# First version of a fused layer kernel: layernorm, selective-scan block and 64-expert top-8 MoE interleaved across five engines with hand-written semaphores

A Trainium2 kernel in raw Bass, reviewed for correctness before it was run.

## The reference

~~~python
import numpy as np
import jax
import jax.numpy as jnp
def _softmax(x, axis=-1):
    return jax.nn.softmax(x, axis=axis)
def _gelu(x):
    return jax.nn.gelu(x, approximate=True)
def _silu(x):
    return jax.nn.silu(x)
def _sigmoid(x):
    return jax.nn.sigmoid(x)
def _layernorm(x, axis=-1, eps=1e-05):
    m = jnp.mean(x, axis=axis, keepdims=True)
    v = jnp.var(x, axis=axis, keepdims=True)
    return (x - m) / jnp.sqrt(v + eps)
def _scatter_add(tgt, idx, src, axis=0):
    return tgt.at[idx].add(src)
def _segment_sum(src, seg, n):
    return jax.ops.segment_sum(src, seg, n)
kernel_name = 'mk_prb_d1_jaxref_r8_5eaeaf'
def setup_inputs(seed: int=0):
    np.random.seed(seed)
    _w = jnp.asarray
    def _L0_attn_setup():
        import jax, jax.numpy as jnp
        import numpy as np
        B, L, D_MODEL = (2, 128, 256)
        D_INNER, D_STATE, D_CONV, DT_RANK = (512, 16, 4, 128)
        def _scan_op(c1, c2):
            a1, b1 = c1
            a2, b2 = c2
            return (a1 * a2, a2 * b1 + b2)
        key = jax.random.key(seed)
        ks = jax.random.split(key, 12)
        s_in = 1.0 / np.sqrt(D_MODEL)
        s_xp = 1.0 / np.sqrt(D_INNER)
        hidden_states = jax.random.normal(ks[0], (B, L, D_MODEL), dtype=jnp.float32)
        in_proj_w = jax.random.uniform(ks[1], (2 * D_INNER, D_MODEL), minval=-s_in, maxval=s_in)
        conv_w = jax.random.uniform(ks[2], (D_INNER, D_CONV), minval=-0.5, maxval=0.5)
        conv_b = jax.random.uniform(ks[3], (D_INNER,), minval=-0.5, maxval=0.5)
        x_proj_w = jax.random.uniform(ks[4], (DT_RANK + 2 * D_STATE, D_INNER), minval=-s_xp, maxval=s_xp)
        dt_std = DT_RANK ** (-0.5)
        dt_proj_w = jax.random.uniform(ks[5], (D_INNER, DT_RANK), minval=-dt_std, maxval=dt_std)
        dt = jnp.exp(jax.random.uniform(ks[6], (D_INNER,)) * (np.log(0.1) - np.log(0.001)) + np.log(0.001))
        dt = jnp.clip(dt, 0.0001)
        dt_proj_b = dt + jnp.log(-jnp.expm1(-dt))
        A_log = jnp.log(jnp.tile(jnp.arange(1, D_STATE + 1, dtype=jnp.float32), (D_INNER, 1)))
        D = jnp.ones((D_INNER,), dtype=jnp.float32)
        out_proj_w = jax.random.uniform(ks[7], (D_MODEL, D_INNER), minval=-s_xp, maxval=s_xp)
        return {'hidden_states': hidden_states, 'in_proj_w': in_proj_w, 'conv_w': conv_w, 'conv_b': conv_b, 'x_proj_w': x_proj_w, 'dt_proj_w': dt_proj_w, 'dt_proj_b': dt_proj_b, 'A_log': A_log, 'D': D, 'out_proj_w': out_proj_w}
    _L0_attn_in = _L0_attn_setup()
    def _L0_ffn_setup():
        import jax, jax.numpy as jnp
        import numpy as np
        NUM_EXPERTS = 64
        TOP_K = 8
        HIDDEN = 256
        INTER = 128
        key = jax.random.key(seed)
        k1, k2, k3, k4 = jax.random.split(key, 4)
        scale = 1.0 / np.sqrt(HIDDEN)
        hidden_states = jax.random.normal(k1, (4, 256, HIDDEN), dtype=jnp.float32)
        gate_w = jax.random.normal(k2, (NUM_EXPERTS, HIDDEN), dtype=jnp.float32) * scale
        w13 = jax.random.normal(k3, (NUM_EXPERTS, 2 * INTER, HIDDEN), dtype=jnp.float32) * scale
        w2 = jax.random.normal(k4, (NUM_EXPERTS, HIDDEN, INTER), dtype=jnp.float32) * (1.0 / np.sqrt(INTER))
        return {'hidden_states': hidden_states, 'gate_w': gate_w, 'w13': w13, 'w2': w2}
    _L0_ffn_in = _L0_ffn_setup()
    _d = {'L0_attn_hidden_states': _L0_attn_in['hidden_states'], 'L0_attn_in_proj_w': _L0_attn_in['in_proj_w'], 'L0_attn_conv_w': _L0_attn_in['conv_w'], 'L0_attn_conv_b': _L0_attn_in['conv_b'], 'L0_attn_x_proj_w': _L0_attn_in['x_proj_w'], 'L0_attn_dt_proj_w': _L0_attn_in['dt_proj_w'], 'L0_attn_dt_proj_b': _L0_attn_in['dt_proj_b'], 'L0_attn_A_log': _L0_attn_in['A_log'], 'L0_attn_D': _L0_attn_in['D'], 'L0_attn_out_proj_w': _L0_attn_in['out_proj_w'], 'L0_ffn_gate_w': _L0_ffn_in['gate_w'], 'L0_ffn_w13': _L0_ffn_in['w13'], 'L0_ffn_w2': _L0_ffn_in['w2']}
    _x0 = _d['L0_attn_hidden_states']
    _d['L0_attn_hidden_states'] = jax.random.normal(jax.random.fold_in(jax.random.key(seed), 1), (2, 512, 256), dtype=_x0.dtype)
    del _x0
    return _d
def reference(L0_attn_hidden_states, L0_attn_in_proj_w, L0_attn_conv_w, L0_attn_conv_b, L0_attn_x_proj_w, L0_attn_dt_proj_w, L0_attn_dt_proj_b, L0_attn_A_log, L0_attn_D, L0_attn_out_proj_w, L0_ffn_gate_w, L0_ffn_w13, L0_ffn_w2):
    def _L0_attn_ref(hidden_states, in_proj_w, conv_w, conv_b, x_proj_w, dt_proj_w, dt_proj_b, A_log, D, out_proj_w):
        import jax, jax.numpy as jnp
        import numpy as np
        B, L, D_MODEL = (2, 128, 256)
        D_INNER, D_STATE, D_CONV, DT_RANK = (512, 16, 4, 128)
        def _scan_op(c1, c2):
            a1, b1 = c1
            a2, b2 = c2
            return (a1 * a2, a2 * b1 + b2)
        d_inner = conv_w.shape[0]
        d_conv = conv_w.shape[1]
        d_state = A_log.shape[1]
        dt_rank = dt_proj_w.shape[1]
        xz = jnp.einsum('bld,ed->ble', hidden_states, in_proj_w)
        x, z = jnp.split(xz, 2, axis=-1)
        x_t = x.transpose(0, 2, 1)
        kern = conv_w[:, None, :]
        x_c = jax.lax.conv_general_dilated(x_t, kern, window_strides=(1,), padding=[(d_conv - 1, 0)], feature_group_count=d_inner)
        x = (x_c + conv_b[None, :, None]).transpose(0, 2, 1)
        x = jax.nn.silu(x)
        x_dbl = jnp.einsum('bld,ed->ble', x, x_proj_w)
        dt = x_dbl[..., :dt_rank]
        Bm = x_dbl[..., dt_rank:dt_rank + d_state]
        Cm = x_dbl[..., dt_rank + d_state:]
        dt = jnp.einsum('blr,dr->bld', dt, dt_proj_w) + dt_proj_b
        dt = jax.nn.softplus(dt + dt_proj_b)
        A = -jnp.exp(A_log)
        deltaA = jnp.exp(dt[..., None] * A)
        deltaB_u = dt[..., None] * Bm[:, :, None, :] * x[..., None]
        _, states = jax.lax.associative_scan(_scan_op, (deltaA, deltaB_u), axis=1)
        y = jnp.sum(states * Cm[:, :, None, :], axis=-1) + x * D
        y = y * z
        return jnp.einsum('bld,ed->ble', y, out_proj_w)
    def _L0_ffn_ref(hidden_states, gate_w, w13, w2):
        import jax, jax.numpy as jnp
        import numpy as np
        NUM_EXPERTS = 64
        TOP_K = 8
        HIDDEN = 256
        INTER = 128
        orig_shape = hidden_states.shape
        x = hidden_states.reshape(-1, HIDDEN)
        logits = jnp.einsum('th,eh->te', x, gate_w)
        probs = jax.nn.softmax(logits, axis=-1)
        topk_w, topk_idx = jax.lax.top_k(probs, TOP_K)
        combine = (jax.nn.one_hot(topk_idx, NUM_EXPERTS, dtype=x.dtype) * topk_w[..., None]).sum(axis=1)
        def step(acc, inp):
            w13_e, w2_e, c = inp
            g = x @ w13_e[:INTER].T
            u = x @ w13_e[INTER:].T
            h = jax.nn.silu(g) * u
            o = h @ w2_e.T
            return (acc + c[:, None] * o, None)
        out0 = jnp.zeros_like(x)
        out, _ = jax.lax.scan(step, out0, (w13, w2, combine.T))
        return out.reshape(orig_shape)
    x = L0_attn_hidden_states
    xn = _layernorm(x, axis=-1)
    x = x + _L0_attn_ref(xn, L0_attn_in_proj_w, L0_attn_conv_w, L0_attn_conv_b, L0_attn_x_proj_w, L0_attn_dt_proj_w, L0_attn_dt_proj_b, L0_attn_A_log, L0_attn_D, L0_attn_out_proj_w) + _L0_ffn_ref(xn, L0_ffn_gate_w, L0_ffn_w13, L0_ffn_w2)
    return x
_drawn_inputs = setup_inputs
def setup_inputs(seed=0):
    import zlib
    import numpy as np
    out = dict(_drawn_inputs(seed))
    spreads = {'L0_attn_D': (1.0, 0.6)}
    factors = {'L0_attn_x_proj_w': 8.0,
     'L0_attn_dt_proj_w': 8.0,
     'L0_attn_dt_proj_b': 8.0,
     'L0_attn_A_log': 8.0}
    for name, (base, spread) in spreads.items():
        noise = np.random.default_rng([zlib.crc32(name.encode()), seed]).standard_normal(out[name].shape)
        drawn = base * np.exp(spread * noise) if base else spread * noise
        out[name] = jnp.asarray(drawn.astype(out[name].dtype))
    for name, factor in factors.items():
        out[name] = (out[name] * factor).astype(out[name].dtype)
    return out
~~~

## The kernel

A first version; none has passed the check yet.

The kernel computes a layernorm, then adds a Mamba-style block and a routed mixture of experts to the residual. Tokens are sorted on chip into 128-row expert tiles: selected experts are counted by scans, each token row is scattered to its slot in DRAM, and each tile's expert weights are fetched by a loaded index. One 128-step software pipeline runs one scan unit and one expert tile per step, with every engine looping on its own and meeting the others only through counting semaphores. Large buffers are reused between phases to fit SBUF, and the tail applies z, projects out, gathers the expert rows and adds the residual.

~~~python
from contextlib import ExitStack
import concourse.bass as bass
from concourse import mybir
F32 = mybir.dt.float32
I32 = mybir.dt.int32
U32 = mybir.dt.uint32
ALU = mybir.AluOpType
ACT = mybir.ActivationFunctionType
AX = mybir.AxisListType
P = 128
B, L, DM = 2, 512, 256
DI, NS, DC, R = 512, 16, 4, 128
E, K, INTER = 64, 8, 128
T = B * L
NT = T // P
KD = DM // P
DT = DI // P
G = B * DT
UNITS = G * NS
TILES = T * K // P + E
WCOL = KD * 2 * INTER + DM
EPS = 1e-5
C = 2
ATANH = (1.0, 0.33333158, 0.20012427, 0.13980709, 0.14087329)
CW, CB, DTB, DSKIP, ALOG, NPAR = 0, DC, DC + 1, DC + 2, DC + 3, DC + 3 + NS
assert UNITS == TILES == P and L == 512 and DM == 2 * P and 2 * INTER == DM
def program(nc, x, w_in, par, w_x, w_dt, w_out, w_gate, w_moe, out, bc_dram, slot_x, slot_y):
    with ExitStack() as ctx:
        def sb(name, shape, dt=F32):
            return ctx.enter_context(nc.sbuf_tensor(name, shape, dt))
        def sem(name):
            return ctx.enter_context(nc.semaphore(name))
        x_sb = sb("x_sb", [P, NT, DM])
        xT = sb("xT", [P, KD, T])
        win = sb("win", [P, KD, 2 * DI])
        xpad = sb("xpad", [P, B, DT, L + DC - 1])
        u = sb("u", [P, B, DT, L])
        dt_sb = sb("dt_sb", [P, G, L])
        dtu = sb("dtu", [P, G, L])
        bc = sb("bc", [P, NS, 2, L])
        wring = sb("wring", [P, 4, WCOL])
        prob = sb("prob", [P, NT, E])
        mask = sb("mask", [P, NT, E])
        key = sb("key", [P, NT, E])
        dbu = sb("dbu", [P, 2, L])
        hc = sb("hc", [P, 2, L])
        wx = sb("wx", [P, DT, R + 2 * NS])
        wdt = sb("wdt", [P, DI])
        wout = sb("wout", [P, DT, DM])
        wgate = sb("wgate", [P, KD, E])
        ident = sb("ident", [P, P])
        ones = sb("ones", [P, P])
        tri = sb("tri", [E, E])
        thr = sb("thr", [E, 8])
        tau = sb("tau", [E, TILES])
        pars = sb("pars", [P, DT, NPAR])
        a_neg = sb("a_neg", [P, G, NS])
        a_pos = sb("a_pos", [P, DT, NS])
        d_col = sb("d_col", [P, G, 1])
        dtb2 = sb("dtb2", [P, DT, 1])
        stats = sb("stats", [P, NT, 6])
        mv = sb("mv", [P, NT, 2])
        ve = sb("ve", [P, NT])
        sd = sb("sd", [P, NT])
        rstd = sb("rstd", [P, NT])
        mx = sb("mx", [P, NT])
        sm = sb("sm", [P, NT])
        rs = sb("rs", [P, NT])
        m8 = sb("m8", [P, NT, K])
        k8 = sb("k8", [P, NT, K])
        c8 = sb("c8", [P, NT, K])
        slot = sb("slot", [P, NT * K], U32)
        slot1 = sb("slot1", [P, NT * K], U32)
        n_tile = sb("n_tile", [E, 1])
        n_junk = sb("n_junk", [E, 8])
        base = sb("base", [E, 1])
        upto = sb("upto", [E, 1])
        tile_e = sb("tile_e", [1, TILES], I32)
        xg = sb("xg", [P, 2, 2, DM])
        xTs = sb("xTs", [P, 2, DM])
        th = sb("th", [P, 2, INTER])
        gt = sb("gt", [P, INTER])
        hh = sb("hh", [P, 2, INTER])
        ysb = sb("ysb", [P, 2, 2, DM])
        PS = [ctx.enter_context(nc.psum_tensor(f"bank{i}", [P, 512], F32)) for i in range(8)]
        zeros = bc[:, 0:2].rearrange("p a b l -> p (a b l)")
        cum = wring[0:E].rearrange("p a b -> p (a b)")[:, 0:T]
        cmp = wring[0:E].rearrange("p a b -> p (a b)")[:, T:T + TILES]
        bcs = dbu
        dtr = hc
        sp_s = xpad[:].rearrange("p b d l -> p (b d l)")[:, 0:G * L].rearrange("p (g l) -> p g l", g=G)
        sp_w = dtu
        sp_p = win[:, :, 0:DI]
        u_g = u[:].rearrange("p b d l -> p (b d) l")
        rows = bc[:].rearrange("p n c l -> p (n c l)").rearrange("p (t k d) -> p t k d", t=NT, k=K)
        match = sp_s.rearrange("p g l -> p (g l)").rearrange("p (t k e) -> p t k e", t=NT, k=K)
        Y_ACC = PS[0]
        DA = [PS[1], PS[2]]
        H = [PS[3], PS[4]]
        XT = [PS[5][:, 0:DM], PS[5][:, DM:2 * DM]]
        GU = [PS[6][:, 0:DM], PS[6][:, DM:2 * DM]]
        YT = [PS[7][:, 0:DM], PS[7][:, DM:2 * DM]]
        ld_x, ld_x1, ld_gate, ld_in, ld_par, ld_wx, ld_wdt, ld_wout = map(
            sem, "ld_x ld_x1 ld_gate ld_in ld_par ld_wx ld_wdt ld_wout".split())
        consts, zset = sem("consts"), sem("zset")
        zeroed = sem("zeroed")
        ln, sd_ready = sem("ln"), sem("sd_ready")
        xt_ps, xt_ready = sem("xt_ps"), sem("xt_ready")
        pe_r, rt, ac_r = sem("pe_r"), sem("rt"), sem("ac_r")
        in_ps, in_ready = sem("in_ps"), sem("in_ready")
        conv, u_ready = sem("conv"), sem("u_ready")
        bc_ps, bc_row, bc_st, bc_ld, bc_ld1 = map(sem, "bc_ps bc_row bc_st bc_ld bc_ld1".split())
        dr_ps, dr_ready = sem("dr_ps"), sem("dr_ready")
        dt_ps, dt_abs, dt_max = sem("dt_ps"), sem("dt_abs"), sem("dt_max")
        sp_a, sp_v, a_exp, small = sem("sp_a"), sem("sp_v"), sem("a_exp"), sem("small")
        scat, ld_res = sem("scat"), sem("ld_res")
        dA_ok, dbu_ok, scan_ok, hc_ok, acc_ok, y_out = map(
            sem, "dA_ok dbu_ok scan_ok hc_ok acc_ok y_out".split())
        xg_ld = [sem("xg_ld0"), sem("xg_ld1")]
        w_ld = [sem(f"w_ld{i}") for i in range(4)]
        y_st = [sem("y_st0"), sem("y_st1")]
        t_ok, xc_ok, gu_ok, th_ok, gt_ok, hh_ok, ye_ok, yc_ok = map(
            sem, "t_ok xc_ok gu_ok th_ok gt_ok hh_ok ye_ok yc_ok".split())
        tick = sem("tick")
        g_ld = [sem(f"g_ld{i}") for i in range(NT)]
        z_ps, z_ok, o_ps, cmb, o_st, c8_ok = map(sem, "z_ps z_ok o_ps cmb o_st c8_ok".split())
        x_t = x.rearrange("(t p) d -> p t d", p=P)
        out_t = out.rearrange("(t p) d -> p t d", p=P)
        slot_x_t = slot_x.rearrange("(i j p) d -> i p j d", j=2, p=P)
        slot_y_t = slot_y.rearrange("(i j p) d -> i p j d", j=2, p=P)
        bc_v = bc_dram.rearrange("(c n) (b l) -> b c n l", c=2, b=B)
        CONSTS = 8
        RT_SUB, RT_PROB, RT_MAX, RT_REP, RT_MASK = 2, 5, 5 + NT, 5 + 2 * NT, 6 + 2 * NT
        RT_CUM0, RT_CUM, RT_NT, RT_BASE, RT_UPTO, RT_POS, RT_CMP, RT_KEY = range(RT_MASK + 1, RT_MASK + 9)
        RT_K8 = RT_KEY + NT
        RT_SLOT, RT_SLOT1, RT_TILE = RT_K8 + 1, RT_K8 + 2, RT_K8 + 3
        block = ctx.enter_context(nc.Block())
        @block.sync
        def _(sp):
            sp.dma_start(x_sb[:, 0:NT // 2], x_t[:, 0:NT // 2]).then_inc(ld_x, 16)
            sp.dma_start(x_sb[:, NT // 2:NT], x_t[:, NT // 2:NT]).then_inc(ld_x1, 16)
            sp.dma_start(wgate[:], w_gate.rearrange("(k p) e -> p k e", p=P)).then_inc(ld_gate, 16)
            sp.dma_start(win[:], w_in.rearrange("(k p) e -> p k e", p=P)).then_inc(ld_in, 16)
            sp.dma_start(pars[:], par.rearrange("(t p) n -> p t n", p=P)).then_inc(ld_par, 16)
            sp.dma_start(wx[:], w_x.rearrange("(t p) n -> p t n", p=P)).then_inc(ld_wx, 16)
            sp.dma_start(wdt[:], w_dt).then_inc(ld_wdt, 16)
            sp.dma_start(wout[:], w_out.rearrange("(t p) n -> p t n", p=P)).then_inc(ld_wout, 16)
            sp.wait_ge(bc_row, B)
            sp.dma_start(bc_dram, bcs[0:2 * NS].rearrange("p b l -> p (b l)")).then_inc(bc_st, 16)
            sp.wait_ge(bc_st, 16)
            sp.wait_ge(zeroed, 256)
            sp.wait_ge(rt, RT_CUM)
            def spread(b, q, done):
                for c in range(2):
                    sp.dma_start(bc[:, 4 * q:4 * q + 4, c], bc_v[b, c, 4 * q:4 * q + 4].partition_broadcast(P)).then_inc(done, 16)
            for q in range(NS // 4):
                spread(0, q, bc_ld)
            sp.wait_ge(rt, RT_TILE)
            def load_w(s, j, wait=None):
                e = sp.value_load(tile_e[0:1, bass.ds(s, 1)], min_val=0, max_val=E - 1)
                if wait is not None:
                    sp.wait_ge(ye_ok, wait)
                sp.dma_start(wring[:, j], w_moe[bass.ds(e, 1)].rearrange("a p n -> p (a n)")).then_inc(w_ld[j], 16)
            def load_x(i, j):
                sp.dma_start(xg[:, j], slot_x_t[bass.ds(i, 1)].rearrange("a p j d -> p (a j) d")).then_inc(xg_ld[j], 16)
            def store_y(i, j):
                sp.dma_start(slot_y_t[bass.ds(i, 1)].rearrange("a p j d -> p (a j) d"), ysb[:, j]).then_inc(y_st[j], 16)
            for j in range(2):
                sp.sem_inc(y_st[j], 16)
            for j in range(3):
                load_w(j, j)
            sp.wait_ge(scat, 16 * NT * K)
            load_x(0, 0)
            load_x(1, 1)
            sp.dma_start(x_sb[:], x_t).then_inc(ld_res, 16)
            def quad(Q, last=False):
                load_w(4 * Q + 3, 3, 4 * Q + 2)
                if not last:
                    sp.wait_ge(t_ok, 4 * Q + 2)
                    load_x(2 * Q + 2, 0)
                    load_w(4 * Q + 4, 0, 4 * Q + 3)
                sp.wait_ge(yc_ok, 4 * Q + 2 + C)
                store_y(2 * Q, 0)
                if not last:
                    load_w(4 * Q + 5, 1, 4 * Q + 4)
                    sp.wait_ge(t_ok, 4 * Q + 4)
                    load_x(2 * Q + 3, 1)
                    load_w(4 * Q + 6, 2, 4 * Q + 5)
                sp.wait_ge(yc_ok, 4 * Q + 4 + C)
                store_y(2 * Q + 1, 1)
            GQ = NS // 4
            with sp.Fori(0, (DT - 1) * GQ) as Q:
                quad(Q)
            for q in range(GQ):
                quad((DT - 1) * GQ + q)
                sp.wait_ge(hc_ok, ((DT - 1) * GQ + q + 1) * 4 + C)
                sp.wait_ge(dbu_ok, ((DT - 1) * GQ + q + 1) * 4)
                spread(1, q, bc_ld1)
            with sp.Fori(DT * GQ, G * GQ - 1) as Q:
                quad(Q)
            quad(G * GQ - 1, last=True)
            for t in range(NT):
                sp.wait_ge(cmb, (K + 2) * (t + 1))
                sp.dma_start(out_t[:, t], x_sb[:, t]).then_inc(o_st, 16)
            sp.wait_ge(o_st, 16 * NT)
        @block.gpsimd
        def _(pool):
            nc.gpsimd.memset(zeros, 0.0).then_inc(zset, 1)
            nc.gpsimd.memset(ones[:], 1.0).then_inc(consts, 1)
            nc.gpsimd.memset(xpad[:, :, :, 0:DC - 1], 0.0).then_inc(consts, 1)
            nc.gpsimd.iota(thr[:], [[P, 8]], base=0, channel_multiplier=0,
                           allow_small_or_imprecise_dtypes=True).then_inc(consts, 1)
            nc.gpsimd.iota(tau[:], [[1, TILES]], base=0, channel_multiplier=0,
                           allow_small_or_imprecise_dtypes=True).then_inc(consts, 1)
            nc.gpsimd.memset(hh[:, 1], 0.0).then_inc(consts, 1)
            nc.gpsimd.memset(wring[:, 3, KD * 2 * INTER:], 0.0).then_inc(consts, 1)
            pool.wait_ge(consts, 6)
            nc.gpsimd.affine_select(out=ident[:], in_=ones[:], compare_op=ALU.is_equal, fill=0.0, base=0,
                                    pattern=[[-1, P]], channel_multiplier=1).then_inc(consts, 1)
            nc.gpsimd.affine_select(out=tri[:], in_=ones[0:E, 0:E], compare_op=ALU.is_gt, fill=0.0, base=0,
                                    pattern=[[1, E]], channel_multiplier=-1).then_inc(consts, 1)
            pool.wait_ge(rt, RT_SLOT)
            pool.wait_ge(zeroed, 256)
            for t in range(NT):
                for k in range(K):
                    pool.indirect_dma_start(
                        slot_x, bass.IndirectOffsetOnAxis(ap=slot[:, t * K + k:t * K + k + 1], axis=0),
                        x_sb[:, t, :], None).then_inc(scat, 16)
            pool.wait_ge(sp_v, 8 * G // 2)
            pool.wait_ge(bc_ld, 2 * 16 * (NS // 4))
            def group(g):
                with pool.Fori(0, NS // 2) as q:
                    for j in range(2):
                        s = g * NS + q * 2 + j
                        pool.wait_ge(scan_ok, s + C - 1)
                        pool.sem_inc(tick, 1)
                        nc.gpsimd.tensor_tensor(
                            dbu[:, j], dtu[:, bass.ds(g, 1)].rearrange("p a l -> p (a l)"),
                            bc[:, bass.ds(q * 2 + j, 1), 0].rearrange("p a l -> p (a l)"), ALU.mult).then_inc(dbu_ok, 1)
            with pool.Fori(0, DT) as g:
                group(g)
            pool.wait_ge(bc_ld1, 2 * 16 * (NS // 4))
            with pool.Fori(DT, G) as g:
                group(g)
            pool.wait_ge(y_st[0], 16 * (TILES // 4) + 16)
            pool.wait_ge(y_st[1], 16 * (TILES // 4) + 16)
            pool.wait_ge(hc_ok, UNITS + C)
            pool.wait_ge(dbu_ok, UNITS)
            for t in range(NT):
                for k in range(K):
                    pool.indirect_dma_start(
                        rows[:, t, k, :], None, slot_y,
                        bass.IndirectOffsetOnAxis(ap=slot1[:, t * K + k:t * K + k + 1], axis=0)).then_inc(g_ld[t], 16)
        @block.vector
        def _(dve):
            for t in range(NT):
                if t % (NT // 2) == 0:
                    dve.wait_ge([ld_x, ld_x1][t // (NT // 2)], 16)
                nc.vector.bn_stats(stats[:, t], x_sb[:, t]).then_inc(ln, 1)
            dve.wait_ge(ln, NT)
            for t in range(NT):
                nc.vector.bn_aggr(mv[:, t], stats[:, t]).then_inc(ln, 1)
            dve.wait_ge(ln, 2 * NT)
            nc.vector.tensor_scalar(ve[:], mv[:, :, 1], EPS, None, ALU.add).then_inc(ln, 1)
            dve.wait_ge(sd_ready, 1)
            nc.vector.reciprocal(rstd[:], sd[:]).then_inc(ln, 1)
            dve.wait_ge(ln, 2 * NT + 2)
            for t in range(NT):
                nc.vector.tensor_scalar(x_sb[:, t], x_sb[:, t], mv[:, t, 0:1], rstd[:, t:t + 1],
                                        ALU.subtract, ALU.mult).then_inc(ln, 1)
            for h in range(2):
                dve.wait_ge(xt_ps, 2 * h + 1)
                nc.vector.tensor_copy(xT[:, 0, h * 512:(h + 1) * 512], PS[2 * h][:]).then_inc(xt_ready, 1)
            logit = PS[4][:].rearrange("p (t e) -> p t e", t=NT)
            dve.wait_ge(pe_r, 1)
            nc.vector.tensor_reduce(mx[:], logit, AX.X, ALU.max).then_inc(rt, 1)
            dve.wait_ge(rt, 1)
            nc.vector.tensor_tensor(prob[:], logit, mx[:].unsqueeze(2).broadcast_to([P, NT, E]), ALU.subtract).then_inc(rt, 1)
            dve.wait_ge(ac_r, 1)
            nc.vector.tensor_reduce(sm[:], prob[:], AX.X, ALU.add).then_inc(rt, 1)
            dve.wait_ge(rt, 3)
            nc.vector.reciprocal(rs[:], sm[:]).then_inc(rt, 1)
            dve.wait_ge(rt, 4)
            nc.vector.tensor_tensor(prob[:], prob[:], rs[:].unsqueeze(2).broadcast_to([P, NT, E]), ALU.mult).then_inc(rt, 1)
            dve.wait_ge(rt, RT_PROB)
            for t in range(NT):
                nc.vector.max(m8[:, t], prob[:, t]).then_inc(rt, 1)
            dve.wait_ge(rt, RT_MAX)
            for t in range(NT):
                nc.vector.match_replace(mask[:, t], m8[:, t], prob[:, t], -1.0).then_inc(rt, 1)
            dve.wait_ge(rt, RT_REP)
            nc.vector.tensor_scalar(mask[:], mask[:], 0.0, None, ALU.is_lt).then_inc(rt, 1)
            def conv_block(d):
                dve.wait_ge(in_ready, 2 * d + 2)
                tap = lambda j: pars[:, d, CW + j:CW + j + 1]
                nc.vector.tensor_scalar(u[:, :, d], xpad[:, :, d, 0:L], tap(0), None, ALU.mult).then_inc(conv, 1)
                for j in range(1, DC):
                    dve.wait_ge(conv, DC * d + j)
                    nc.vector.scalar_tensor_tensor(u[:, :, d], xpad[:, :, d, j:j + L], tap(j), u[:, :, d],
                                                   ALU.mult, ALU.add).then_inc(conv, 1)
            dve.wait_ge(ld_par, 16)
            dve.wait_ge(consts, CONSTS)
            conv_block(0)
            conv_block(1)
            dve.wait_ge(pe_r, 2)
            dve.wait_ge(zset, 1)
            zrow = zeros[0:E, 0:512]
            nc.vector.tensor_tensor_scan(cum[:, 0:512], zrow, PS[5][0:E, :], 0.0, ALU.add, ALU.add).then_inc(rt, 1)
            dve.wait_ge(rt, RT_CUM0)
            nc.vector.tensor_tensor_scan(cum[:, 512:1024], zrow, PS[6][0:E, :], cum[:, 511:512], ALU.add, ALU.add).then_inc(rt, 1)
            dve.wait_ge(rt, RT_CUM)
            nc.vector.tensor_scalar(n_junk[:], thr[:], cum[:, T - 1:T], None, ALU.is_lt, ALU.add,
                                    accum_out=n_tile[:]).then_inc(rt, 1)
            dve.wait_ge(pe_r, 3)
            nc.vector.tensor_scalar(base[:], PS[4][0:E, 0:1], float(P), None, ALU.mult).then_inc(rt, 1)
            dve.wait_ge(rt, RT_NT)
            nc.vector.tensor_tensor(upto[:], PS[4][0:E, 0:1], n_tile[:], ALU.add).then_inc(rt, 1)
            dve.wait_ge(rt, RT_BASE)
            nc.vector.tensor_scalar(cum, cum, base[:], None, ALU.add).then_inc(rt, 1)
            dve.wait_ge(rt, RT_UPTO)
            nc.vector.tensor_scalar(cmp, tau[:], upto[:], None, ALU.is_ge).then_inc(rt, 1)
            dve.wait_ge(pe_r, 4)
            nc.vector.tensor_tensor(key[:].rearrange("p t e -> p (t e)"), mask[:].rearrange("p t e -> p (t e)"),
                                    PS[7][:], ALU.mult).then_inc(rt, 1)
            dve.wait_ge(rt, RT_KEY)
            for t in range(NT):
                nc.vector.max(k8[:, t], key[:, t]).then_inc(rt, 1)
            dve.wait_ge(rt, RT_K8)
            k8f = k8[:].rearrange("p t k -> p (t k)")
            nc.vector.tensor_scalar(slot[:], k8f, -1.0, None, ALU.add).then_inc(rt, 1)
            nc.vector.tensor_scalar(slot1[:], k8f, float(P - 1), None, ALU.add).then_inc(rt, 1)
            dve.wait_ge(pe_r, 5)
            nc.vector.tensor_scalar(tile_e[:], PS[4][0:1, P:P + TILES], float(E - 1), None, ALU.min).then_inc(rt, 1)
            conv_block(2)
            conv_block(3)
            dve.wait_ge(a_exp, 1)
            for b in range(B):
                nc.vector.tensor_scalar(a_neg[:, b * DT:(b + 1) * DT], a_pos[:], -1.0, None, ALU.mult).then_inc(small, 1)
                nc.vector.tensor_copy(d_col[:, b * DT:(b + 1) * DT], pars[:, :, DSKIP:DSKIP + 1]).then_inc(small, 1)
            nc.vector.tensor_scalar(dtb2[:], pars[:, :, DTB:DTB + 1], 2.0, None, ALU.mult).then_inc(small, 1)
            dve.wait_ge(small, 5)
            def fraction(c):
                for g in (2 * c, 2 * c + 1):
                    dve.wait_ge(dt_abs, g + 1)
                    nc.vector.tensor_scalar(dt_sb[:, g], PS[4 + g % 4][:], dtb2[:, g % DT], 0.0, ALU.add, ALU.max).then_inc(dt_max, 1)
                two = slice(2 * c, 2 * c + 2)
                dve.wait_ge(sp_a, 4 * c + 2)
                nc.vector.reciprocal(sp_w[:, two], sp_w[:, two]).then_inc(sp_v, 1)
                dve.wait_ge(sp_v, 8 * c + 1)
                nc.vector.tensor_tensor(sp_s[:, two], sp_s[:, two], sp_w[:, two], ALU.mult).then_inc(sp_v, 1)
                dve.wait_ge(sp_a, 4 * c + 4)
                nc.vector.tensor_tensor(sp_p, sp_p, sp_w[:, two], ALU.mult).then_inc(sp_v, 1)
                for n, a in enumerate((ATANH[2], ATANH[1])):
                    dve.wait_ge(sp_v, 8 * c + 3 + n)
                    nc.vector.scalar_tensor_tensor(sp_p, sp_p, a, sp_w[:, two], ALU.add, ALU.mult).then_inc(sp_v, 1)
                dve.wait_ge(sp_v, 8 * c + 5)
                nc.vector.scalar_tensor_tensor(sp_p, sp_p, ATANH[0], sp_s[:, two], ALU.add, ALU.mult).then_inc(sp_v, 1)
                dve.wait_ge(sp_v, 8 * c + 6)
                dve.wait_ge(dt_max, 2 * c + 2)
                nc.vector.scalar_tensor_tensor(dt_sb[:, two], sp_p, 2.0, dt_sb[:, two], ALU.mult, ALU.add).then_inc(sp_v, 1)
                dve.wait_ge(sp_v, 8 * c + 7)
                nc.vector.tensor_tensor(dtu[:, two], dt_sb[:, two], u_g[:, two], ALU.mult).then_inc(sp_v, 1)
            for c in range(G // 2):
                fraction(c)
            dve.wait_ge(sp_v, 8 * G // 2)
            for s_ in (scan_ok, hc_ok, hh_ok, gt_ok):
                dve.sem_inc(s_, C)
            dve.sem_inc(y_out, 1)
            def group(g):
                with dve.Fori(0, NS // 2) as q:
                    for j in range(2):
                        s = g * NS + q * 2 + j
                        n = q * 2 + j
                        dve.wait_ge(dA_ok, s + 1)
                        dve.wait_ge(dbu_ok, s + 1)
                        dve.wait_ge(hc_ok, s + C - 1)
                        nc.vector.tensor_tensor_scan(H[j][:], DA[j][:], dbu[:, j], 0.0, ALU.mult, ALU.add).then_inc(scan_ok, 1)
                        dve.wait_ge(acc_ok, s + C - 1)
                        dve.wait_ge(scan_ok, s + C + 1)
                        nc.vector.tensor_tensor(hc[:, j], H[j][:], bc[:, bass.ds(n, 1), 1].rearrange("p a l -> p (a l)"),
                                                ALU.mult).then_inc(hc_ok, 1)
                        dve.wait_ge(th_ok, s + 1)
                        dve.wait_ge(hh_ok, s + C)
                        nc.vector.scalar_tensor_tensor(gt[:], th[:, j], 1.0, GU[j][:, 0:INTER], ALU.add, ALU.mult).then_inc(gt_ok, 1)
                        dve.wait_ge(ye_ok, s + 1)
                        dve.wait_ge(gt_ok, s + C + 1)
                        nc.vector.scalar_tensor_tensor(hh[:, j], gt[:], 0.5, GU[j][:, INTER:2 * INTER], ALU.mult, ALU.mult).then_inc(hh_ok, 1)
                dve.wait_ge(acc_ok, (g + 1) * NS + C)
                ug = u_g[:, bass.ds(g, 1)].rearrange("p a l -> p (a l)")
                nc.vector.scalar_tensor_tensor(ug, ug, d_col[:, bass.ds(g, 1)].rearrange("p a l -> p (a l)"), Y_ACC[:],
                                               ALU.mult, ALU.add).then_inc(y_out, 1)
            with dve.Fori(0, G) as g:
                group(g)
            kb = key[:].unsqueeze(2).broadcast_to([P, NT, K, E])
            nc.vector.tensor_tensor(match, kb, k8[:].unsqueeze(3).broadcast_to([P, NT, K, E]), ALU.is_equal).then_inc(c8_ok, 1)
            dve.wait_ge(c8_ok, 1)
            nc.vector.tensor_tensor(match, match, prob[:].unsqueeze(2).broadcast_to([P, NT, K, E]), ALU.mult).then_inc(c8_ok, 1)
            dve.wait_ge(c8_ok, 2)
            nc.vector.tensor_reduce(c8[:], match, AX.X, ALU.add).then_inc(c8_ok, 1)
            dve.wait_ge(y_out, G + 1)
            for g in range(G):
                dve.wait_ge(z_ps, g + 1)
                nc.vector.tensor_tensor(u_g[:, g], u_g[:, g], PS[1 + g % 4][:], ALU.mult).then_inc(z_ok, 1)
            dve.wait_ge(c8_ok, 3)
            dve.wait_ge(ld_res, 16)
            for t in range(NT):
                dve.wait_ge(g_ld[t], 16 * K)
                for k in range(K):
                    if k:
                        dve.wait_ge(cmb, (K + 2) * t + k)
                    nc.vector.scalar_tensor_tensor(x_sb[:, t], rows[:, t, k], c8[:, t, k:k + 1], x_sb[:, t],
                                                   ALU.mult, ALU.add).then_inc(cmb, 1)
                dve.wait_ge(o_ps, t + 1)
                dve.wait_ge(cmb, (K + 2) * t + K)
                nc.vector.tensor_tensor(x_sb[:, t], x_sb[:, t], PS[5 + t % 2][:, 0:DM], ALU.add).then_inc(cmb, 2)
        @block.scalar
        def _(act):
            act.wait_ge(zset, 1)
            rows_per = P * 2 * 2 * L // DM
            for i in range(16):
                act.dma_start(slot_x[i * T:(i + 1) * T].rearrange("(p r) d -> p (r d)", p=P), zeros).then_inc(zeroed, 16)
            act.wait_ge(ln, 2 * NT + 1)
            nc.scalar.activation(sd[:], ve[:], ACT.Sqrt).then_inc(sd_ready, 1)
            for h in range(2):
                act.wait_ge(xt_ps, 2 * h + 2)
                nc.scalar.copy(xT[:, 1, h * 512:(h + 1) * 512], PS[2 * h + 1][:]).then_inc(xt_ready, 1)
            act.wait_ge(ld_par, 16)
            nc.scalar.activation(a_pos[:], pars[:, :, ALOG:ALOG + NS], ACT.Exp).then_inc(a_exp, 1)
            act.wait_ge(rt, RT_SUB)
            nc.scalar.activation(prob[:], prob[:], ACT.Exp).then_inc(ac_r, 1)
            act.wait_ge(consts, CONSTS)
            for i in range(G):
                d, b = i // B, i % B
                act.wait_ge(in_ps, i + 1)
                nc.scalar.copy(xpad[:, b, d, DC - 1:], PS[i % 4][:]).then_inc(in_ready, 1)
            for d in range(DT):
                act.wait_ge(conv, DC * (d + 1))
                nc.scalar.activation(u[:, :, d], u[:, :, d], ACT.Silu, bias=pars[:, d, CB:CB + 1]).then_inc(u_ready, 1)
            for b in range(B):
                act.wait_ge(bc_ps, b + 1)
                nc.scalar.copy(bcs[0:2 * NS, b], PS[2 + b][0:2 * NS, :]).then_inc(bc_row, 1)
            for b in range(B):
                act.wait_ge(dr_ps, b + 1)
                nc.scalar.copy(dtr[:, b], PS[b][:]).then_inc(dr_ready, 1)
            act.wait_ge(small, 5)
            for c in range(G // 2):
                for g in (2 * c, 2 * c + 1):
                    act.wait_ge(dt_ps, g + 1)
                    nc.scalar.activation(sp_s[:, g], PS[4 + g % 4][:], ACT.Abs, bias=dtb2[:, g % DT]).then_inc(dt_abs, 1)
                two = slice(2 * c, 2 * c + 2)
                act.wait_ge(dt_abs, 2 * c + 2)
                nc.scalar.activation(sp_s[:, two], sp_s[:, two], ACT.Exp, scale=-1.0).then_inc(sp_a, 1)
                act.wait_ge(sp_a, 4 * c + 1)
                nc.scalar.activation(sp_w[:, two], sp_s[:, two], ACT.Copy, bias=2.0).then_inc(sp_a, 1)
                act.wait_ge(sp_v, 8 * c + 2)
                nc.scalar.activation(sp_w[:, two], sp_s[:, two], ACT.Square).then_inc(sp_a, 1)
                act.wait_ge(sp_a, 4 * c + 3)
                nc.scalar.activation(sp_p, sp_w[:, two], ACT.Copy, bias=ATANH[3], scale=ATANH[4]).then_inc(sp_a, 1)
            act.wait_ge(sp_v, 8 * G // 2)
            act.sem_inc(xc_ok, C)
            act.sem_inc(yc_ok, C)
            def group(g):
                with act.Fori(0, NS // 4) as q:
                    for j4 in range(4):
                        j, i = j4 % 2, j4 // 2
                        n = q * 4 + j4
                        s = g * NS + n
                        act.wait_ge(scan_ok, s + C - 1)
                        act.sem_inc(tick, 1)
                        nc.scalar.activation(DA[j][:], dt_sb[:, bass.ds(g, 1)].rearrange("p a l -> p (a l)"), ACT.Exp,
                                             scale=a_neg[:, bass.ds(g, 1), bass.ds(n, 1)].rearrange("p a l -> p (a l)")).then_inc(dA_ok, 1)
                        act.wait_ge(t_ok, s + 1)
                        act.wait_ge(gu_ok, s + C - 1)
                        nc.scalar.copy(xTs[:, j], XT[j]).then_inc(xc_ok, 1)
                        act.wait_ge(ye_ok, s + 2)
                        if j4 % 2 == 0:
                            act.wait_ge(y_st[i], (g * (NS // 4) + q) * 16 + 16)
                        nc.scalar.copy(ysb[:, i, j], YT[1 - j]).then_inc(yc_ok, 1)
                        act.wait_ge(gu_ok, s + C + 1)
                        act.wait_ge(hh_ok, s + C - 1)
                        nc.scalar.activation(th[:, j], GU[j][:, 0:INTER], ACT.Tanh, scale=0.5).then_inc(th_ok, 1)
            with act.Fori(0, G) as g:
                group(g)
        @block.tensor
        def _(pe):
            pe.wait_ge(consts, CONSTS)
            for h in range(2):
                pe.wait_ge(ln, 2 * NT + 2 + (h + 1) * NT // 2)
                for k in range(KD):
                    for t in range(NT // 2):
                        mm = nc.tensor.transpose(PS[2 * h + k][:, t * P:(t + 1) * P],
                                                 x_sb[:, h * NT // 2 + t, k * P:(k + 1) * P], ident[:])
                    mm.then_inc(xt_ps, 1)
            pe.wait_ge(xt_ready, 4)
            pe.wait_ge(ld_gate, 16)
            for t in range(NT):
                for k in range(KD):
                    mm = nc.tensor.matmul(PS[4][:, t * E:(t + 1) * E], xT[:, k, t * P:(t + 1) * P], wgate[:, k],
                                          start=(k == 0), stop=(k == KD - 1))
            mm.then_inc(pe_r, 1)
            pe.wait_ge(ld_in, 16)
            for i in range(G):
                d, b = i // B, i % B
                if i >= 4:
                    pe.wait_ge(in_ready, i - 3)
                for k in range(KD):
                    mm = nc.tensor.matmul(PS[i % 4][:], win[:, k, d * P:(d + 1) * P], xT[:, k, b * L:(b + 1) * L],
                                          start=(k == 0), stop=(k == KD - 1))
                mm.then_inc(in_ps, 1)
            pe.wait_ge(rt, RT_MASK)
            for t in range(NT):
                mm = nc.tensor.transpose(PS[5 + t // 4][0:E, t % 4 * P:(t % 4 + 1) * P], mask[:, t], ident[:])
            mm.then_inc(pe_r, 1)
            pe.wait_ge(rt, RT_NT)
            nc.tensor.matmul(PS[4][0:E, 0:1], tri[:], n_tile[:], start=True, stop=True).then_inc(pe_r, 1)
            pe.wait_ge(rt, RT_POS)
            for t in range(NT):
                mm = nc.tensor.transpose(PS[7][:, t * E:(t + 1) * E], cum[:, t * P:(t + 1) * P], ident[0:E, 0:E])
            mm.then_inc(pe_r, 1)
            pe.wait_ge(rt, RT_CMP)
            nc.tensor.matmul(PS[4][0:1, P:P + TILES], ones[0:E, 0:1], cmp, start=True, stop=True).then_inc(pe_r, 1)
            pe.wait_ge(u_ready, DT)
            pe.wait_ge(ld_wx, 16)
            pe.wait_ge(in_ready, G)
            for b in range(B):
                for k in range(DT):
                    mm = nc.tensor.matmul(PS[2 + b][0:2 * NS], wx[:, k, R:], u[:, b, k], start=(k == 0), stop=(k == DT - 1))
                mm.then_inc(bc_ps, 1)
            for b in range(B):
                for k in range(DT):
                    mm = nc.tensor.matmul(PS[b][:], wx[:, k, 0:R], u[:, b, k], start=(k == 0), stop=(k == DT - 1))
                mm.then_inc(dr_ps, 1)
            pe.wait_ge(ld_wdt, 16)
            pe.wait_ge(rt, RT_TILE)
            for g in range(G):
                pe.wait_ge(dr_ready, g // DT + 1)
                if g >= 4:
                    pe.wait_ge(dt_max, g - 3)
                nc.tensor.matmul(PS[4 + g % 4][:], wdt[:, g % DT * P:(g % DT + 1) * P], dtr[:, g // DT],
                                 start=True, stop=True).then_inc(dt_ps, 1)
            pe.wait_ge(dt_abs, G)
            pe.wait_ge(dt_max, G)
            pe.sem_inc(gu_ok, C)
            pe.sem_inc(acc_ok, C)
            pe.sem_inc(ye_ok, 1)
            def step(g, q, j4, first):
                j = j4 % 2
                s = g * NS + q * 4 + j4
                if j == 0:
                    pe.wait_ge(xg_ld[j4 // 2], (g * (NS // 4) + q) * 16 + 16)
                pe.wait_ge(xc_ok, s + C)
                for k in range(KD):
                    mm = nc.tensor.transpose(XT[j][:, k * P:(k + 1) * P], xg[:, j4 // 2, j, k * P:(k + 1) * P], ident[:])
                mm.then_inc(t_ok, 1)
                pe.wait_ge(hh_ok, s + C)
                pe.wait_ge(yc_ok, s + C)
                nc.tensor.matmul(YT[1 - j], hh[:, 1 - j], wring[:, (j4 + 3) % 4, 2 * DM:2 * DM + DM],
                                 start=True, stop=True).then_inc(ye_ok, 1)
                pe.wait_ge(w_ld[j4], (g * (NS // 4) + q) * 16 + 16)
                pe.wait_ge(xc_ok, s + C + 1)
                for half in range(2):
                    for k in range(KD):
                        mm = nc.tensor.matmul(GU[j][:, half * P:(half + 1) * P],
                                              wring[:, j4, k * 2 * P + half * P:k * 2 * P + (half + 1) * P],
                                              xTs[:, j, k * P:(k + 1) * P], start=(k == 0), stop=(k == KD - 1))
                mm.then_inc(gu_ok, 1)
                pe.wait_ge(hc_ok, s + C + 1)
                if first:
                    pe.wait_ge(y_out, g + 1)
                nc.tensor.matmul(Y_ACC[:], ident[:], hc[:, j], start=first, stop=True, skip_group_check=True).then_inc(acc_ok, 1)
            with pe.Fori(0, G) as g:
                for j4 in range(4):
                    step(g, 0, j4, j4 == 0)
                with pe.Fori(1, NS // 4) as q:
                    for j4 in range(4):
                        step(g, q, j4, False)
            for g in range(G):
                d, b = g % DT, g // DT
                if g >= 4:
                    pe.wait_ge(z_ok, g - 3)
                for k in range(KD):
                    mm = nc.tensor.matmul(PS[1 + g % 4][:], win[:, k, DI + d * P:DI + (d + 1) * P], xT[:, k, b * L:(b + 1) * L],
                                          start=(k == 0), stop=(k == KD - 1))
                mm.then_inc(z_ps, 1)
            pe.wait_ge(ld_wout, 16)
            for t in range(NT):
                b, c = t // (L // P), t % (L // P)
                pe.wait_ge(z_ok, (b + 1) * DT)
                if t >= 2:
                    pe.wait_ge(cmb, (K + 2) * (t - 1))
                for k in range(DT):
                    mm = nc.tensor.matmul(PS[5 + t % 2][:, 0:DM], u[:, b, k, c * P:(c + 1) * P], wout[:, k],
                                          start=(k == 0), stop=(k == DT - 1))
                mm.then_inc(o_ps, 1)
def kernel(**inputs):
    import numpy as np
    import concourse.bacc as bacc
    from concourse.bass_utils import run_bass_kernel_spmd as run
    a = {k: np.asarray(v) for k, v in inputs.items()}
    x = a["L0_attn_hidden_states"].reshape(T, DM)
    par = np.concatenate([a["L0_attn_conv_w"], a["L0_attn_conv_b"][:, None], a["L0_attn_dt_proj_b"][:, None],
                          a["L0_attn_D"][:, None], a["L0_attn_A_log"]], axis=1)
    w13 = a["L0_ffn_w13"].transpose(0, 2, 1)
    w13 = w13.reshape(E, KD, P, 2 * INTER).transpose(0, 2, 1, 3).reshape(E, P, KD * 2 * INTER)
    w_moe = np.concatenate([w13, a["L0_ffn_w2"].transpose(0, 2, 1)], axis=2)
    arrays = {
        "x": x, "w_in": a["L0_attn_in_proj_w"].T, "par": par, "w_x": a["L0_attn_x_proj_w"].T,
        "w_dt": a["L0_attn_dt_proj_w"].T, "w_out": a["L0_attn_out_proj_w"].T, "w_gate": a["L0_ffn_gate_w"].T,
        "w_moe": w_moe,
    }
    arrays = {k: np.ascontiguousarray(v) for k, v in arrays.items()}
    nc = bacc.Bacc("TRN2", target_bir_lowering=False, num_devices=1)
    args = [nc.dram_tensor(k, v.shape, F32, kind="ExternalInput").ap() for k, v in arrays.items()]
    out = nc.dram_tensor("out", (T, DM), F32, kind="ExternalOutput").ap()
    bc_dram = nc.dram_tensor("bc_dram", (2 * NS, T), F32).ap()
    slot_x = nc.dram_tensor("slot_x", (TILES * P, DM), F32).ap()
    slot_y = nc.dram_tensor("slot_y", (TILES * P, DM), F32).ap()
    program(nc, *args, out, bc_dram, slot_x, slot_y)
    r = run(nc, [arrays], core_ids=[0])
    return r.results[0]["out"].reshape(B, L, DM)
~~~

## The check

The check is the build for the chip, then a run in the instruction-level simulator with its race detector on. The run must end, and the outputs must be finite and agree with the reference within bounds. The ways it can end:

A. it passes
B. a data race: two accesses to the same memory (SBUF, PSUM or DRAM) that nothing orders, a PSUM bank conflict among them
C. a semaphore race: a wait that different increments can meet, or an increment or clear that is not ordered with a wait and can change what the wait sees
D. deadlock or hang: instructions wait on each other for ever, whether the build finds the cycle, the simulator stops, or the run times out
E. NaN or inf turns up in an output or on the way
F. wrong values: finite, but they differ from the reference by more than the check allows
G. a read of memory that was never written or still holds another tile's data, or an access out of bounds
H. the build refuses the kernel: no space, an operand or instruction that the hardware rules do not allow, or a check of the builder such as low-precision accumulation
I. the chip stops the program with an error

## The review, before the run

**Space.** The SBUF tensors sum to about 209.7 KB per partition against roughly 213 KB usable. All eight PSUM banks are taken. It fits narrowly.

**Setup counts.** `ln` runs 8, 16, 17, 18, 26, and PE waits for 22 and 26. `rt` increments follow the `RT_*` names in program order. `pe_r` reaches 5 in the order DVE expects. `consts` totals 8. DMA semaphores with several transfers in flight (`zeroed`, `bc_ld`, `bc_ld1`, `scat`, `g_ld`) are waited only at their full totals.

**Aliases.**
- `zeros` inside `bc` is overwritten only after `zeroed` 256 and `RT_CUM`.
- `cum` and `cmp` in `wring` are dead before `load_w`, because SP waits `RT_TILE`.
- `sp_s` over `xpad` follows all conv reads, and `sp_p` over `win` follows `in_ps` 8.
- `dtr` in `hc` is released through `acc_ok`, which PE raises after `dt_abs` and `dt_max`.
- `rows` over `bc` waits `hc_ok` 130 and `dbu_ok` 128.
- `x_sb` is reloaded after `scat` 1024.

**Main loop, shared banks.** `XT`, `GU` and `YT` each put both halves in one bank, so PE must not write one half while the other is read. The Trainium skill's "PSUM — Partial Sum Buffer" counts even disjoint columns as a collision.
- Bank 5: PE waits `xc_ok >= s + C`, so copy s-1 is done.
- Bank 7: PE waits `yc_ok >= s + C`.
- Bank 6: PE passed `hh_ok >= s + C` before `GU`, so tanh, `gt` and `hh` of s-1 are done. ACT and DVE reads are ordered by `th_ok`.
- `DA` and `H` use separate banks per parity and are guarded by `scan_ok` and `hc_ok` at s + C - 1.
- `Y_ACC` has its own bank. The `start=True` matmuls elsewhere cannot clear its bits, and `y_out` guards its restart.

**Main loop, SBUF rings.** `load_w(4Q+3, 3, 4Q+2)` waits until the down-projection of step 4Q has read slot 3. The other three slots follow the same pattern. `load_x` waits for both transposes. ACT waits for the previous `y_st` before refilling `ysb`. `hh[:, j]` waits `ye_ok >= s + 1`, which covers the step that read it. The batch-1 `spread` waits for both readers of its rows.

**Deadlock.** Within a step the order is dA, dbu, scan, hc, acc, with transpose, xc, GU, th, gt, hh beside it. Every cross-step wait points backwards. SP's order inside `quad` also resolves: everything step 4Q+2 needs was issued by the previous quad. `quad(15)` needs no batch-1 data.

**Routing.** Outputs land one tile late, and `slot1` adds 128 to match. At most 127 tiles are used, so the highest row is 16383. Step 0 multiplies zeroed `hh[:, 1]` by zeroed `wring[:, 3, 512:]`, so no NaN enters. Unused tiles hold zeros, and `tile_e` is clamped to 63.

**Numerics.** The bias is added twice, as in the reference. `log1p` through atanh keeps relative accuracy for very negative inputs. `A` reaches about -4.3e9 but only multiplies `dt >= 0`, so nothing overflows.

**Tail.** `cmb` rises by 8 + 2 per tile. The waits at (K+2)(t+1), (K+2)t + k and (K+2)(t-1) all match. Banks 1 to 6 are free through `hc_ok` and `z_ok`.

**Least trust.** The line `ALU.add).then_inc(cmb, 2)` is a compute completion of 2, whereas the Trainium skill's overview, "Trainium Kernel Development and Optimization", says compute semaphores go up by 1. The arithmetic is right if the builder accepts it. Next is the set of 64 scatters in flight on `slot_x`: their rows are distinct, but a detector that takes the whole tensor as the target would object. Neither is a logical error in the ordering.

Chances: A 60%, B 11%, C 5%, D 5%, E 1%, F 4%, G 2%, H 11%, I 1%.

Forecast: A

## The result

The version passed the check.

## Why

The pass fits a design in which the shared buffers in the main loop have semaphores that count steps or transfers, and the waits that guard reuse name the use that must be over. No variant with a wait removed is shown, so each slip below is worked out from the code and marked not run.

**Halves of one bank.** `XT`, `GU` and `YT` each split a bank, so PE must not write one half while the other is read. `xc_ok` starts at C = 2 and stands at s + 2 once the copy of step s-1 is done. That is the value in `pe.wait_ge(xc_ok, s + C)`. `pe.wait_ge(yc_ok, s + C)` does the same for bank 7, and `pe.wait_ge(hh_ok, s + C)` for bank 6. One less in the `hh_ok` wait would let the `GU` matmuls of step s write bank 6 while DVE still reads the other half: a bank conflict (not run). After step 0 the `xc_ok` wait before the transposes repeats a count that PE already met in `pe.wait_ge(xc_ok, s + C + 1)` of the step before, so one less there would change nothing.

**Banks read by two engines.** In the softplus phase ACT and DVE both read `PS[4 + g % 4]`. `dve.wait_ge(dt_abs, g + 1)` holds DVE until Abs is done. `pe.wait_ge(dt_max, g - 3)` then releases the bank to PE.

**The accumulator.** `Y_ACC` is alone in bank 0, so the `start=True` matmuls in banks 5 to 7 cannot disturb its sum. Only step 0 of each group starts afresh, because the first trip is peeled with `j4 == 0`. That step waits `y_out >= g + 1`, which DVE raises after it reads the last group's sum.

**Weight ring.** Tile t is down-projected in step t + 1. `ye_ok` starts at 1, so it reaches t + 3 when slot t % 4 is free. `load_w(4 * Q + 3, 3, 4 * Q + 2)` replaces tile 4Q - 1 and waits for 4Q + 2, which agrees; the other three slots agree too. With 4Q + 1 at Q = 0, the starting value alone would meet the wait. The load could then overwrite slot 3 while step 0 reads its zeros (not run).

**Batch switch.** The second `spread` overwrites `bc` rows that Pool and DVE both read. SP waits on both: `hc_ok` and `dbu_ok` through the last step of the quad just finished. `quad(15)` waits no further than step 63, the last of batch 0. SP can therefore reach the last `spread` without any step that lies behind Pool's wait on `bc_ld1`.

**One tile late.** The output of tile t lands in rows of tile t + 1, and `slot1` is `slot` plus 128. At most 127 tiles are used, since (8192 + 64 × 127) / 128 is 127.5, so the top row is 16383. Without the 128, each gather would take the output of the tile before, or step 0's zeros for tile 0: finite, wrong values (not run).

**The tail.** Each output tile adds eight increments of 1 and one of 2 to `cmb`. With 1 in place of 2, tile 1 at k = 1 would wait for 11 while `cmb` stood at 10. Nothing else increments `cmb`, so DVE would hang (not run).

The pass settles the review's two doubts for this check: the increment of 2 was accepted, and the 64 scatters in flight on `slot_x` drew no report. It does not show how close the values came to the bounds. Nor does it show which waits could be dropped, or what the never-awaited `tick` increments are for.

## On a chip

The Trainium skill, "VectorE: DVE Perf Modes", warns that on trn2 high-rate semaphore increments from one engine can deadlock another, and that dense completion increments from several engines should be spaced; this loop makes many such increments, and the pass does not settle that risk. Chip timing stays open as well, since no chip run is shown.

## The review in hindsight

The forecast was right. The step that decided it was taking the three split banks one by one and tying each to a wait, for example "PE waits `xc_ok >= s + C`, so copy s-1 is done". It also checked both readers of the batch-1 rows and the reach of `quad(15)`, the likeliest place for a deadlock.

There is a real gap. The review covered bank sharing in the main loop and the tail, but not in the phases before the loop. The softplus phase has ACT's Abs and DVE's max reading the same bank, and the page it cites says that two reads can collide. `dve.wait_ge(dt_abs, g + 1)` closes it, but the review never says so.

"Every cross-step wait points backwards" was stated rather than worked through, though the code bears it out. Its least-trusted line, `then_inc(cmb, 2)`, was a fair doubt about what the builder accepts, and the review was right that the arithmetic holds.

## What to carry to other kernels

In a hand-synchronised pipeline, write down each semaphore's starting value and its value after step s, then check that each reuse comes after a wait that reaches the value at which the last user is done, and note which earlier waits on the same engine already cover it. Treat a PSUM bank split into halves as one resource, and check two readers on different engines as well as a writer against a reader. Where a buffer is refilled in mid-loop, find every engine that reads it and confirm that the refill waits on all of them.
